# A change to a kernel

A Trainium2 kernel in Tile for eight cores. Each change is traced through the code before it is run; then its result is given, and at the end why.

## The inputs

From the reference program:

~~~python
kernel_name = 'mk_seq_postln_d1_jaxref_r4_91b065'
~~~

The reference program's inputs, by name, type and shape, before any split over the cores:

~~~text
L0_attn_hidden_states: bfloat16 [8, 1024, 256]
L0_attn_Wq: bfloat16 [256, 256]
L0_attn_bq: bfloat16 [256]
L0_attn_Wk: bfloat16 [256, 256]
L0_attn_bk: bfloat16 [256]
L0_attn_Wv: bfloat16 [256, 256]
L0_attn_bv: bfloat16 [256]
L0_attn_Wo: bfloat16 [256, 256]
L0_attn_bo: bfloat16 [256]
L0_ffn_ln1_g: bfloat16 [256]
L0_ffn_ln1_b: bfloat16 [256]
L0_ffn_w1: bfloat16 [1024, 256]
L0_ffn_b1: bfloat16 [1024]
L0_ffn_ln2_g: bfloat16 [1024]
L0_ffn_ln2_b: bfloat16 [1024]
L0_ffn_w2: bfloat16 [256, 1024]
L0_ffn_b2: bfloat16 [256]
~~~

## The kernel

This version passes the check below.

~~~python
from contextlib import ExitStack
import concourse.bass as bass
from concourse import mybir
from concourse.libnrt import (
    PhysicalAddress,
    get_dma_mask_from_physical,
    logical_to_physical_core_id,
)
ACT = mybir.ActivationFunctionType
ALU = mybir.AluOpType
AX = mybir.AxisListType
ENG = mybir.EngineType
BF16 = mybir.dt.bfloat16
F32 = mybir.dt.float32
EPS = 1e-5
CORES = ("core_a", "core_b", "hbm")
def input_shard_spec():
    return {
        "L0_attn_hidden_states": (CORES, None, None),
        "L0_ffn_w1": (CORES, None),
        "L0_ffn_w2": (None, CORES),
        "L0_ffn_ln2_g": (CORES,),
        "L0_ffn_ln2_b": (CORES,),
    }
def kernel(tc, ins, outs):
    nc = tc.nc
    out = outs[0]
    x = ins["L0_attn_hidden_states"]
    PE, DVE, SC, GP = nc.tensor, nc.vector, nc.scalar, nc.gpsimd
    with ExitStack() as ctx:
        cst = ctx.enter_context(tc.tile_pool(name="cst", bufs=1))
        ps_mm = ctx.enter_context(tc.tile_pool(name="psmm", bufs=8, space=bass.MemoryType.PSUM))
        def T(shape, dt, name):
            return cst.tile(shape, dt, name=name)
        def mm():
            return ps_mm.tile([128, 512], F32, name="mmps", tag="mm")
        def tpt():
            return ps_mm.tile([128, 2, 512], BF16, name="tpps", tag="mm")
        po_t = mm
        CHUNKS = [(t, 1) for t in range(8)]
        NCH = len(CHUNKS)
        recv = [T([128, 8, n * 256], BF16, "recv%d" % k) for k, (_, n) in enumerate(CHUNKS)]
        sc_all = T([128, 8, 2], F32, "sc_all")
        t1_all = T([128, 8, 2, 128], BF16, "t1_all")
        t2c = T([128, 8, 258], BF16, "t2c")
        DVE.memset(t2c[:, :, 256:257], 1.0 / 1024.0)
        DVE.memset(t2c[:, :, 257:258], -1.0 / 1024.0)
        p4_all = T([128, 8, 4], F32, "p4_all")
        shared = [sc_all[:], t1_all[:], t2c[:], p4_all[:]] + [r[:] for r in recv]
        ctx.enter_context(tc.manual_schedule())
        cc = ctx.enter_context(
            tc.collective(replica_groups=[list(range(8))], shared_outs=shared, sems=4 + NCH))
        sem_sc, sem_t1, sem_t2, sem_p4 = cc.sems[0:4]
        sem_o = cc.sems[4:]
        def peer(arm, r):
            base = arm.logical - arm.logical % 8
            phys = logical_to_physical_core_id(base + r, arm.node_id_4)
            return PhysicalAddress.from_phys(phys, node_id=arm.node_id_4), phys
        def push(arm, dst, src, sem, r):
            pa, phys = peer(arm, r)
            mask = get_dma_mask_from_physical(arm.pa.phys, phys)
            cc.remote_dma(dst, src, remote_sem=sem, pid=pa.pnc, routing_id=pa.rid, dma_engine_mask=mask)
            return bin(mask).count("1")
        def push_all(arm, dst, src, sem):
            near, far = [], []
            cross = 0
            for d in range(8):
                pa, phys = peer(arm, d)
                mask = get_dma_mask_from_physical(arm.pa.phys, phys)
                one = bass.Dst(dst, rid=pa.rid, pnc=pa.pnc, write_sem=sem.sem)
                if mask == 0xFFFF:
                    near.append(one)
                else:
                    far.append(one)
                    cross |= mask
            assert len(near) == 4 and len(far) == 4 and bin(cross).count("1") == 8
            cc.remote_dma_fused([
                bass.RemoteDMATransfer(dma_engine_mask=0xFFFF & ~cross, src=bass.Src(src), dsts=near),
                bass.RemoteDMATransfer(dma_engine_mask=cross, src=bass.Src(src), dsts=far),
            ])
        x_sb = T([128, 8, 256], BF16, "x_sb")
        xv = x[0, :, :].rearrange("(p t) d -> p t d", t=8)
        wn = {nm: T([128, 2, 256], BF16, nm + "_n") for nm in ("Wk", "Wv", "Wq", "Wo")}
        wsh = T([128, 512], BF16, "wsh")
        def wload(eng, nm):
            eng.dma_start(wn[nm][:], ins["L0_attn_" + nm][:, :].rearrange("(c p) d -> p c d", p=128))
        warm = T([128, 128], BF16, "warm")
        DVE.memset(warm[:], 0.0)
        bpad = T([128, 256], BF16, "bpad")
        DVE.memset(bpad[:], 0.0)
        off = {}
        vrowa = T([128, 128], BF16, "vrowa")
        DVE.memset(vrowa[:], 0.0)
        vrowb = T([128, 128], BF16, "vrowb")
        DVE.memset(vrowb[:], 0.0)
        bvrow = T([128, 256], BF16, "bvrow")
        DVE.memset(bvrow[:], 0.0)
        def rows(dst, eng, lst):
            r0 = 0
            for nm, n in lst:
                eng.dma_start(dst[r0:r0 + n, :], ins[nm][:].rearrange("(c p) -> c p", p=128))
                off[nm] = r0
                r0 += n
        wload(nc.scalar, "Wk")
        nc.sync.dma_start(x_sb[:, 0:2, :], xv[:, 0:2, :])
        nc.sync.dma_start(bpad[0:1, :], ins["L0_attn_bk"][:].unsqueeze(0))
        nc.scalar.dma_start(wsh[:, 256:512].rearrange("p (c h) -> p c h", c=2),
                            ins["L0_ffn_w2"][:, :].rearrange("(c p) h -> p c h", p=128))
        nc.sync.dma_start(wsh[:, 0:256], ins["L0_ffn_w1"][:, :])
        nc.sync.dma_start(x_sb[:, 2:4, :], xv[:, 2:4, :])
        nc.sync.dma_start(x_sb[:, 4:6, :], xv[:, 4:6, :])
        nc.sync.dma_start(x_sb[:, 6:8, :], xv[:, 6:8, :])
        rows(vrowa, nc.sync, [("L0_attn_bq", 2)])
        bo_b = T([128, 256], BF16, "bo_b")
        nc.sync.dma_start(bo_b[:], ins["L0_attn_bo"][:].partition_broadcast(128))
        wload(nc.sync, "Wq")
        nc.sync.dma_start(bvrow[0:1, :], ins["L0_attn_bv"][:].unsqueeze(0))
        wload(nc.sync, "Wv")
        wload(nc.sync, "Wo")
        rows(vrowb, nc.sync, [("L0_ffn_ln2_g", 1), ("L0_ffn_ln2_b", 1), ("L0_ffn_b2", 2), ("L0_ffn_ln1_g", 2),
                              ("L0_ffn_ln1_b", 2), ("L0_ffn_b1", 8)])
        SC.preload_act_table_set("natural_log_exp_and_others")
        ones = T([128, 128], BF16, "ones")
        DVE.memset(ones[:], 1.0)
        ones_f = T([128, 128], F32, "ones_f")
        DVE.memset(ones_f[:], 1.0)
        eps6 = T([128, 1], F32, "eps6")
        DVE.memset(eps6[:], 1e-6)
        inv1024 = T([128, 1], BF16, "inv1024")
        DVE.memset(inv1024[:], 1.0 / 1024.0)
        ident = T([128, 128], BF16, "ident")
        GP.memset(ident[:], 0.0)
        GP.affine_select(out=ident[:], in_=ident[:], compare_op=ALU.not_equal, fill=1.0, base=0,
                         pattern=[[-1, 128]], channel_multiplier=1)
        hm8 = T([128, 8], BF16, "hm8")
        GP.memset(hm8[:], 1.0)
        GP.affine_select(out=hm8[:], in_=hm8[:], compare_op=ALU.is_ge, fill=0.0, base=0,
                         pattern=[[-16, 8]], channel_multiplier=1)
        GP.affine_select(out=hm8[:], in_=hm8[:], compare_op=ALU.is_ge, fill=0.0, base=15,
                         pattern=[[16, 8]], channel_multiplier=-1)
        dsel = T([128, 1152], BF16, "dsel")
        DVE.memset(dsel[:], 0.0)
        wkT = T([128, 2, 256], BF16, "wkT")
        wvT = T([128, 2, 256], BF16, "wvT")
        wqT = T([128, 2, 256], BF16, "wqT")
        woT = T([128, 2, 256], BF16, "woT")
        xT = T([128, 2, 1024], BF16, "xT")
        k_sb = T([128, 8, 256], BF16, "k_sb")
        q_sb = T([128, 2, 1024], BF16, "q_sb")
        tps = {}
        def wt_pe(nm):
            tps[nm] = tpt()
            for dc in range(2):
                for c in range(2):
                    PE.transpose(tps[nm][:, dc, c * 128:(c + 1) * 128], wn[nm][:, c, dc * 128:(dc + 1) * 128], ident[:])
        def wo_pe():
            tps["Wo"] = mm()
            for dc in range(2):
                for c in range(2):
                    PE.matmul(tps["Wo"][:, dc * 256:(dc + 1) * 256], wn["Wo"][:, c, dc * 128:(dc + 1) * 128],
                              cmat[:, c, :], start=(c == 0), stop=(c == 1))
        def wo_cp(eng):
            copy(eng, woT[:].rearrange("p g d -> p (g d)"), tps["Wo"][:])
        mps = {}
        mbo = T([128, 1], F32, "mbo")
        mean = T([128, 8], F32, "mean")
        nm16 = T([128, 8], F32, "nm16")
        nmean = T([128, 8], F32, "nmean")
        vs = T([128, 8], F32, "vs")
        inv256 = T([128, 1], BF16, "inv256")
        DVE.memset(inv256[:], 1.0 / 256.0)
        bojunk = T([128, 256], BF16, "bojunk")
        VSC = (1.0 + EPS) ** 0.5 / 16.0
        def bo_mean():
            SC.activation(bojunk[:], bo_b[:], ACT.Copy, scale=1.0 / 256.0, accum_out=mbo[:])
        def x_mean(pr):
            if not mps:
                mps[0] = mm()
            for t in (2 * pr, 2 * pr + 1):
                for dc in range(2):
                    PE.matmul(mps[0][:, t:t + 1], xT[:, dc, t * 128:(t + 1) * 128], inv256[:],
                              start=(dc == 0), stop=(dc == 1))
        def mean_cp():
            DVE.tensor_scalar(mean[:], mps[0][:, 0:8], mbo[:], None, ALU.add)
        def mean_neg():
            GP.tensor_scalar(nm16[:], mean[:], -VSC, None, ALU.mult)
            GP.tensor_scalar(nmean[:], mean[:], -1.0, None, ALU.mult)
        def wt_cp(nm, dst, ev):
            copy(ev, dst[:], tps[nm][:, :, 0:256])
        def xt_pe(pr):
            tps[pr] = tpt()
            for tt in range(2):
                for dc in range(2):
                    PE.transpose(tps[pr][:, dc, tt * 128:(tt + 1) * 128],
                                 x_sb[:, pr * 2 + tt, dc * 128:(dc + 1) * 128], ident[:])
        def xt_cp(pr, ev):
            copy(ev, xT[:, :, pr * 256:(pr + 1) * 256], tps[pr][:, :, 0:256])
        kps, fr, fe = {}, {}, {}
        seen = {}
        def acc(key, total):
            seen[key] = seen.get(key, 0) + 1
            return dict(start=seen[key] == 1, stop=seen[key] == total, skip_group_check=True)
        def kt(pr):
            if pr not in kps:
                kps[pr] = mm()
            return kps[pr]
        def k_bias(pr):
            for tt in range(2):
                PE.matmul(kt(pr)[:, tt * 256:(tt + 1) * 256], ones[:], bpad[:], **acc(("k", pr), 6))
        def k_half(pr, tt):
            t = pr * 2 + tt
            sl = slice(t * 128, (t + 1) * 128)
            o = kt(pr)[:, tt * 256:(tt + 1) * 256]
            for dc in range(2):
                PE.matmul(o, xT[:, dc, sl], wkT[:, dc, :], **acc(("k", pr), 6))
        def f_exp(key):
            fe[key] = T([128, 512], BF16, "fe%s" % str(key).replace(", ", "_").strip("()"))
            SC.activation(fe[key][:], fr[key][0][:], ACT.Exp, scale=fr[key][1])
        def k_relu(pr, eng=SC):
            r = T([128, 512], F32, "frk%d" % pr)
            if eng is SC:
                SC.activation(r[:], kps[pr][:], ACT.Relu, scale=-1.0)
            else:
                DVE.tensor_scalar(r[:], kps[pr][:], 0.0, None, ALU.min)
            fr[pr] = (r, -1.0 if eng is SC else 1.0)
        def k_max(pr):
            DVE.scalar_tensor_tensor(out=k_sb[:, pr * 2:pr * 2 + 2, :].rearrange("p t d -> p (t d)"), in0=kps[pr][:],
                                     scalar=1.0, in1=fe[pr][:], op0=ALU.add, op1=ALU.max)
        hps = mm()
        ksps = mm()
        def h_acc(t):
            for g in range(2):
                PE.matmul(ksps[:, g:g + 1], k_sb[:, t, g * 128:(g + 1) * 128], ones[:, 0:1],
                          **acc("ks", 16))
            for c in range(2):
                PE.matmul(hps[:, c * 256:(c + 1) * 256], x_sb[:, t, c * 128:(c + 1) * 128], k_sb[:, t, :],
                          **acc("h", 16))
        qps = {}
        def q_proj(n, g):
            pq = mm()
            qps[n, g] = pq
            ns = slice(n * 512, (n + 1) * 512)
            gs = slice(g * 128, (g + 1) * 128)
            for dc in range(2):
                PE.matmul(pq[:], wqT[:, dc, gs], xT[:, dc, ns], start=(dc == 0), stop=(dc == 1))
        def q_relu(n, g, eng=SC):
            r = T([128, 512], F32, "frq%d%d" % (n, g))
            p = qps[n, g]
            if eng is SC:
                SC.activation(r[:], p[:], ACT.Relu, scale=-1.0, bias=nbq[:, g:g + 1])
            else:
                DVE.tensor_scalar(r[:], p[:], bq[:, g:g + 1], 0.0, ALU.add, ALU.min)
            fr[n, g] = (r, -1.0 if eng is SC else 1.0)
        def q_max(n, g):
            DVE.scalar_tensor_tensor(out=q_sb[:, g, n * 512:(n + 1) * 512], in0=qps[n, g][:], scalar=bq1[:, g:g + 1],
                                     in1=fe[n, g][:], op0=ALU.add, op1=ALU.max)
        absum = T([128, 2], F32, "absum")
        junk = T([128, 256], BF16, "junk")
        sc_send = T([128, 2], F32, "sc_send")
        cmat = T([128, 2, 256], BF16, "cmat")
        hm = T([128, 8, 16], BF16, "hm")
        hmf = hm[:].rearrange("p a b -> p (a b)")
        emat = T([128, 4, 16, 16], BF16, "emat")
        emv = emat[:].rearrange("p c (g b) i -> p c g (b i)", g=2)
        nhalf = T([128, 8], F32, "nhalf")
        cola = T([128, 4], F32, "cola")
        colb = T([128, 16], F32, "colb")
        nbq = T([128, 2], F32, "nbq")
        bq1 = T([128, 2], F32, "bq1")
        bq = cola[:, 0:2]
        ksb = T([128, 2], BF16, "ksb")
        krow = T([128, 256], BF16, "krow")
        DVE.memset(krow[:], 0.0)
        xb = T([128, 8, 256], BF16, "xb")
        lnb = T([128, 1], BF16, "lnb")
        def col(nm, i=0, n=1):
            return colb[:, off[nm] + i:off[nm] + i + n]
        h_sb = T([128, 2, 256], BF16, "h_sb")
        kvm = T([128, 2, 128], BF16, "kvm")
        m_sb = T([128, 2, 256], BF16, "m_sb")
        qn = T([128, 2, 1024], BF16, "qn")
        s2 = T([128, 2], F32, "s2")
        delta = T([128, 2], F32, "delta")
        thr = T([128, 2], F32, "thr")
        nthr = T([128, 2], F32, "nthr")
        gd = T([128, 1], F32, "gd")
        thi = T([128, 512], BF16, "thi")
        tlo = T([128, 512], BF16, "tlo")
        tq = T([128, 512], BF16, "tq")
        t1s = T([128, 2, 128], BF16, "t1s")
        t2s = T([128, 256], BF16, "t2s")
        t2raw = T([128, 256], BF16, "t2raw")
        p4s = T([128, 4], F32, "p4s")
        hn = T([128, 8, 256], BF16, "hn")
        xc = T([128, 8, 256], F32, "xc")
        hT = T([128, 2, 1024], BF16, "hT")
        rin = T([128, 2, 8], F32, "rin")
        rr = T([128, 2, 8], F32, "rr")
        rho = T([128, 8], F32, "rho")
        s4 = T([128, 4], F32, "s4")
        ccol = T([128, 4], BF16, "ccol")
        crow = T([128, 256], F32, "crow")
        t2f = T([128, 256], BF16, "t2f")
        py = {}
        sc4 = T([128, 4, 2], F32, "sc4")
        sc2 = T([128, 2, 2], F32, "sc2")
        def scales(k):
            if k == 0:
                GP.tensor_tensor(out=sc4[:], in0=sc_all[:, 0:4, :], in1=sc_all[:, 4:8, :], op=ALU.add)
                GP.tensor_tensor(out=sc2[:], in0=sc4[:, 0:2, :], in1=sc4[:, 2:4, :], op=ALU.add)
                GP.tensor_tensor(out=s2[:], in0=sc2[:, 0, :], in1=sc2[:, 1, :], op=ALU.add)
                GP.tensor_scalar(thr[:], s2[:], 0.5 / 262144.0, 0.5e-5, ALU.mult, ALU.max)
            elif k == 1:
                GP.tensor_scalar(nthr[:], s2[:], -0.5 / 262144.0, -0.5e-5, ALU.mult, ALU.min)
            else:
                GP.tensor_scalar(delta[:], s2[:], 1.0 / 262144.0, 1e-5, ALU.mult, ALU.max)
        def quant(i, step, eng=GP):
            sl = slice(i * 256, (i + 1) * 256)
            w = wsh[:, sl]
            if step == 0:
                eng.tensor_scalar(thi[:, sl], w, thr[:, i:i + 1], None, ALU.is_gt)
            elif step == 1:
                eng.tensor_scalar(tlo[:, sl], w, nthr[:, i:i + 1], None, ALU.is_lt)
            else:
                eng.tensor_tensor(out=tq[:, sl], in0=thi[:, sl], in1=tlo[:, sl], op=ALU.subtract)
        dns, lns, zs, zbs = {}, {}, {}, {}
        def den(n):
            dns[n] = mm()
            k = 0
            for g in range(2):
                for c in range(4):
                    o = c * 256 + g * 128
                    PE.matmul(dns[n][:, 0:128], dsel[:, o:o + 128], q_sb[:, g, (n * 4 + c) * 128:(n * 4 + c + 1) * 128],
                              start=(k == 0), stop=(k == 7))
                    k += 1
        def z_ln(n):
            lns[n] = T([128, 128], F32, "lnz%d" % n)
            SC.activation(lns[n][:], dns[n][:, 0:128], ACT.Ln, bias=eps6[:])
        def z_exp(n):
            zs[n] = T([128, 128], BF16, "zz%d" % n)
            SC.activation(zs[n][:], lns[n][:], ACT.Exp, scale=-1.0)
        def z_add(n):
            lns[n] = T([128, 128], F32, "zr%d" % n)
            DVE.tensor_scalar(lns[n][:], dns[n][:, 0:128], 1e-6, None, ALU.add)
        def z_rec(n):
            DVE.reciprocal(out=lns[n][:], in_=lns[n][:])
        def z_cp(n, eng=None):
            zs[n] = T([128, 128], BF16, "zc%d" % n)
            (eng or DVE).tensor_copy(zs[n][:], lns[n][:])
        def zb(n, pr):
            zbs[n, pr] = mm()
            for g in range(2):
                for cc_ in range(2):
                    o = g * 256 + cc_ * 128
                    PE.matmul(zbs[n, pr][:, o:o + 128], emv[:, pr * 2 + cc_, g, :], zs[n][:], start=True, stop=True)
        def qn_mul(n, pr):
            ns = slice(n * 512 + pr * 256, n * 512 + (pr + 1) * 256)
            DVE.tensor_tensor(out=qn[:, :, ns], in0=q_sb[:, :, ns],
                              in1=zbs[n, pr][:].rearrange("p (g t) -> p g t", g=2), op=ALU.mult)
        def x_bo(t, eng=GP):
            eng.tensor_tensor(out=xb[:, t, :], in0=x_sb[:, t, :], in1=bo_b[:], op=ALU.add)
        def y_pre(pr):
            if pr not in py:
                py[pr] = mm()
            PE.matmul(py[pr][:], ident[:], xb[:, pr * 2:pr * 2 + 2, :].rearrange("p t d -> p (t d)"),
                      **acc(("y", pr), 5))
        def y_mm(t):
            if t // 2 not in py:
                py[t // 2] = mm()
            o = py[t // 2][:, (t % 2) * 256:(t % 2 + 1) * 256]
            for g in range(2):
                PE.matmul(o, qn[:, g, t * 128:(t + 1) * 128], m_sb[:, g, :], **acc(("y", t // 2), 5))
        def yt(t):
            return py[t // 2][:, (t % 2) * 256:(t % 2) * 256 + 256]
        yjunk = [T([128, 256], BF16, "yjunk%d" % t) for t in range(8)]
        def y_var(t):
            SC.activation(yjunk[t][:], yt(t), ACT.Square, scale=VSC, bias=nm16[:, t:t + 1], accum_out=vs[:, t:t + 1])
        nmr = T([128, 8], F32, "nmr")
        hts = {}
        def ht_pe(p, dc, n=2):
            hts[p, dc] = tpt()
            for i in range(n):
                PE.transpose(hts[p, dc][:, 0, i * 128:(i + 1) * 128], hn[:, p * 2 + i, dc * 128:(dc + 1) * 128], ident[:])
        def ht_cp(p, dc, eng, n=2):
            o = hT[:, dc, p * 256:p * 256 + n * 128]
            if eng is SC:
                SC.activation(o, hts[p, dc][:, 0, 0:n * 128], ACT.Identity,
                              scale=col("L0_ffn_ln1_g", dc), bias=col("L0_ffn_ln1_b", dc))
            else:
                DVE.tensor_scalar(o, hts[p, dc][:, 0, 0:n * 128], col("L0_ffn_ln1_g", dc), col("L0_ffn_ln1_b", dc),
                                  ALU.mult, ALU.add)
        def y_nmr(a, b, eng=GP):
            eng.tensor_tensor(out=nmr[:, a:b], in0=nmean[:, a:b], in1=rr[:, 1, a:b], op=ALU.mult)
        def y_norm(t, eng=None):
            if eng is SC:
                SC.activation(hn[:, t, :], yt(t), ACT.Identity, scale=rr[:, 1, t:t + 1], bias=nmr[:, t:t + 1])
            else:
                DVE.tensor_scalar(hn[:, t, :], yt(t), mean[:, t:t + 1], rr[:, 1, t:t + 1], ALU.subtract, ALU.mult)
        def r_pow(a, b):
            GP.tensor_tensor(out=rr[:, 1, a:b], in0=rin[:, 1, a:b], in1=nhalf[:, 0:b - a], op=ALU.pow)
        def rin1(a, b, eng=DVE):
            eng.tensor_scalar(rin[:, 1, a:b], vs[:, a:b], EPS * EPS, None, ALU.add)
        def rin0(a, b, eng=DVE):
            eng.tensor_scalar(rin[:, 0, a:b], vs[:, a:b], 1.0 / (1.0 + EPS), EPS, ALU.mult, ALU.add)
        def rho0(a, b):
            GP.tensor_tensor(out=rr[:, 0, a:b], in0=rin[:, 0, a:b], in1=nhalf[:, 0:b - a], op=ALU.pow)
        def rho1(a, b):
            GP.tensor_tensor(out=rho[:, a:b], in0=rin[:, 1, a:b], in1=rr[:, 1, a:b], op=ALU.mult)
        def rho2(a, b):
            GP.tensor_tensor(out=rho[:, a:b], in0=rho[:, a:b], in1=rr[:, 0, a:b], op=ALU.mult)
        def x1_mul(t, eng=GP):
            if eng is DVE:
                DVE.tensor_scalar(xc[:, t, :], hn[:, t, :], rho[:, t:t + 1], None, ALU.mult)
            elif eng is SC:
                SC.activation(xc[:, t, :], hn[:, t, :], ACT.Copy, scale=rho[:, t:t + 1])
            else:
                GP.tensor_tensor(out=xc[:, t, :], in0=hn[:, t, :], in1=rho[:, t:t + 1].to_broadcast([128, 256]),
                                 op=ALU.mult)
        def x1_add(t, eng=GP):
            eng.tensor_tensor(out=xc[:, t, :], in0=xc[:, t, :], in1=crow[:], op=ALU.add)
        def x1_res(t):
            DVE.scalar_tensor_tensor(out=xc[:, t, :], in0=hn[:, t, :], scalar=rho[:, t:t + 1], in1=crow[:],
                                     op0=ALU.mult, op1=ALU.add)
        gT = T([128, 8, 1024], BF16, "gT")
        g2 = T([128, 8, 1024], BF16, "g2")
        osb = [T([128, n * 256], BF16, "osb%d" % k) for k, (_, n) in enumerate(CHUNKS)]
        nv = T([128, 8], F32, "nv")
        rs = T([128, 8], F32, "rs")
        sz = T([128, 8], F32, "sz")
        rf = T([128, 8], F32, "rf")
        pfs = {}
        def f1(a, b, j):
            pfs[a, j] = mm()
            for dc in range(2):
                PE.matmul(pfs[a, j][:, 0:b - a], t1_all[:, j, dc, :], hT[:, dc, a:b], start=(dc == 0), stop=(dc == 1))
        def gelu(a, b, j):
            SC.activation(gT[:, j, a:b], pfs[a, j][:, 0:b - a], ACT.Gelu, scale=delta[:, 0:1],
                          bias=col("L0_ffn_b1", j))
        def gsq(a, b, j, eng):
            if eng is SC:
                SC.activation(g2[:, j, a:b], gT[:, j, a:b], ACT.Square)
            else:
                eng.tensor_tensor(out=g2[:, j, a:b], in0=gT[:, j, a:b], in1=gT[:, j, a:b], op=ALU.mult)
        po = {}
        def f2(t, j):
            if t not in po:
                po[t] = mm()
            PE.matmul(po[t][:, 0:258], gT[:, j, t * 128:(t + 1) * 128], t2c[:, j, 0:258],
                      **acc(("o", t), 16))
        def f2s(t, js):
            if t not in po:
                po[t] = mm()
            for j in js:
                PE.matmul(po[t][:, 258:259], g2[:, j, t * 128:(t + 1) * 128], t2c[:, j, 256:257],
                          **acc(("o", t), 16))
        zt = {}
        for t in range(8):
            zt[t] = T([128, 257], F32, "zt_%d" % t)
            DVE.memset(zt[t][:, 256:257], 16.0 * EPS ** 0.5)
        def t_nv(t):
            DVE.tensor_scalar(nv[:, t:t + 1], po[t][:, 256:257], po[t][:, 257:258], po[t][:, 258:259],
                              ALU.mult, ALU.add)
        def t_rs(a, b):
            GP.tensor_tensor(out=rs[:, a:b], in0=vv[:, a:b], in1=nhalf[:, 0:b - a], op=ALU.pow)
        vv = T([128, 8], F32, "vv")
        def t_vv(a, b, eng=DVE):
            eng.tensor_scalar(vv[:, a:b], nv[:, a:b], EPS, EPS, ALU.add, ALU.max)
        def t_z(t):
            DVE.scalar_tensor_tensor(out=zt[t][:, 0:256], in0=po[t][:, 0:256], scalar=rs[:, t:t + 1], in1=xc[:, t, :],
                                     op0=ALU.mult, op1=ALU.add)
        def t_sq(t, eng):
            c = slice(t, t + 1)
            if eng is SC:
                jk = T([128, 257], F32, "jkt%d" % t)
                SC.activation(jk[:], zt[t][:], ACT.Square, scale=0.0625, accum_out=sz[:, c])
            else:
                jk = T([128, 256], F32, "jkv%d" % t)
                DVE.tensor_tensor_reduce(out=jk[:], in0=zt[t][:, 0:256], in1=zt[t][:, 0:256], scale=1.0 / 256.0,
                                         scalar=EPS, op0=ALU.mult, op1=ALU.add, accum_out=sz[:, c])
        def t_rf(*ts):
            c = slice(ts[0], ts[-1] + 1)
            GP.tensor_tensor(out=rf[:, c], in0=sz[:, c], in1=nhalf[:, 0:len(ts)], op=ALU.pow)
        def t_c(t, eng):
            k = [i for i, (a, n) in enumerate(CHUNKS) if a <= t < a + n][0]
            o = osb[k][:, (t - CHUNKS[k][0]) * 256:(t - CHUNKS[k][0] + 1) * 256]
            if eng is SC:
                SC.activation(o, zt[t][:, 0:256], ACT.Copy, scale=rf[:, t:t + 1])
            else:
                eng.tensor_scalar(o, zt[t][:, 0:256], rf[:, t:t + 1], None, ALU.mult)
        ov = out[:, :, :].rearrange("r (p t) d -> p r t d", t=8)
        def ship(k):
            t0, n = CHUNKS[k]
            ts = slice(t0, t0 + n)
            for arm in tc.SwitchCoreId([ENG.Pool, ENG.SP], n=256):
                r = arm.logical % 8
                if r:
                    push(arm, recv[k][:, r, :], osb[k][:], sem_o[k], 0)
                else:
                    cc.wait_entry_barrier(synchronizes=[recv[k][:]])
                    nc.sync.dma_start(ov[:, 0, ts, :], osb[k][:].rearrange("p (t d) -> p t d", t=n))
                    total = sum(bin(get_dma_mask_from_physical(peer(arm, s)[1], arm.pa.phys)).count("1")
                                for s in range(1, 8))
                    cc.wait_inc(sem_o[k], total, acquire=[recv[k][:]])
                    nc.sync.dma_start(ov[:, 1:8, ts, :], recv[k][:, 1:8, :].rearrange("p r (t d) -> p r t d", t=n))
        pt = {}
        def pe_pa():
            pt["pa"] = mm()
            PE.matmul(pt["pa"][:, 0:2], ones_f[:], absum[:], start=True, stop=True)
        def pe_tpv():
            pt["tpv"] = tpt()
            PE.transpose(pt["tpv"][:, 0, 0:128], vrowa[:], ident[:])
        def pe_t1():
            pt["t1"] = tpt()
            for dc in range(2):
                PE.transpose(pt["t1"][:, dc, 0:128], tq[:, dc * 128:(dc + 1) * 128], ident[:])
        def pe_colb():
            pt["colb"] = tpt()
            PE.transpose(pt["colb"][:, 0, 0:128], vrowb[:], ident[:])
        def pe_pkr():
            pt["pkr"] = mm()
            for g in range(2):
                PE.matmul(pt["pkr"][0:1, g * 128:(g + 1) * 128], ksb[:, g:g + 1], ident[:], start=True, stop=True)
        def pe_pkv():
            pt["pkv"] = mm()
            for g in range(2):
                gs = slice(g * 128, (g + 1) * 128)
                for dc in range(2):
                    PE.matmul(pt["pkv"][:, gs], wvT[:, dc, gs], h_sb[:, dc, gs], start=(dc == 0), stop=False)
                PE.matmul(pt["pkv"][:, gs], bvrow[:, gs], krow[:, gs], start=False, stop=True)
        def kvmask():
            for g in range(2):
                DVE.tensor_tensor(out=kvm[:, g, :], in0=pt["pkv"][:, g * 128:(g + 1) * 128], in1=hmf, op=ALU.mult)
        def pe_pm():
            pt["pm"] = mm()
            for g in range(2):
                PE.matmul(pt["pm"][:, g * 256:(g + 1) * 256], kvm[:, g, :], woT[:, g, :], start=True, stop=True)
        def pe_p2():
            pt["p2"] = mm()
            for c in range(2):
                PE.matmul(pt["p2"][:, 0:256], tq[:, 256 + c * 128:256 + (c + 1) * 128], cmat[:, c, :],
                          start=(c == 0), stop=(c == 1))
        def pe_pp1():
            if "pp" not in pt:
                pt["pp"] = mm()
            for c in range(2):
                PE.matmul(pt["pp"][:, c:c + 1], t2raw[:, c * 128:(c + 1) * 128], lnb[:], start=True, stop=True)
        def pe_pp2():
            if "pp" not in pt:
                pt["pp"] = mm()
            for c in range(2):
                PE.matmul(pt["pp"][:, 2 + c:3 + c], t2s[:, c * 128:(c + 1) * 128], inv1024[:], start=True, stop=True)
        def pe_pb(qi):
            if "pb" not in pt:
                pt["pb"] = mm()
            for c in range(2):
                PE.matmul(pt["pb"][:, qi * 256:(qi + 1) * 256],
                          ccol[:, qi * 2 + c:qi * 2 + c + 1].to_broadcast([128, 128]), cmat[:, c, :],
                          start=(c == 0), stop=(c == 1))
        def dummy(n):
            if "keep" not in pt:
                pt["keep"] = mm()
            for _ in range(n):
                PE.matmul(pt["keep"][:, 0:128], warm[:], warm[:], start=True, stop=True)
        def warm_up(n):
            w_ = mm()
            for _ in range(n):
                PE.matmul(w_[:, 0:128], warm[:], warm[:], start=True, stop=True)
        def copy(eng, o, i_):
            if eng is SC:
                SC.copy(o, i_)
            else:
                eng.tensor_copy(o, i_)
        def h_cp(eng):
            copy(eng, h_sb[:].rearrange("p c d -> p (c d)"), hps[:])
        def m_cp(eng):
            copy(eng, m_sb[:].rearrange("p g d -> p (g d)"), pt["pm"][:])
        def krow_cp(eng):
            copy(eng, krow[0:1, :], pt["pkr"][0:1, 0:256])
        def t1_cp(eng):
            copy(eng, t1s[:], pt["t1"][:, :, 0:128])
        def colb_cp(eng):
            copy(eng, colb[:], pt["colb"][:, 0, 0:16])
        def t2raw_cp(eng):
            copy(eng, t2raw[:], pt["p2"][:, 0:256])
        def crow_cp(eng):
            copy(eng, crow[:], pt["pb"][:, 0:256])
        def make_emat():
            DVE.tensor_copy(emat[:], ident[:].rearrange("p (c r) -> p c r", r=32)[:, :, 0:16].unsqueeze(3)
                            .to_broadcast([128, 4, 16, 16]))
        def make_cmat():
            GP.memset(cmat[:], -1.0 / 256.0)
            for c in range(2):
                GP.affine_select(out=cmat[:, c, :], in_=cmat[:, c, :], compare_op=ALU.not_equal,
                                 fill=1.0 - 1.0 / 256.0, base=c * 128, pattern=[[-1, 256]], channel_multiplier=1)
        def make_hm():
            GP.tensor_copy(hm[:], hm8[:].unsqueeze(2).to_broadcast([128, 8, 16]))
        def w_abs(i):
            SC.activation(junk[:], wsh[:, i * 256:(i + 1) * 256], ACT.Abs, accum_out=absum[:, i:i + 1])
        def make_dsel():
            DVE.tensor_tensor(
                out=dsel[:].rearrange("p (c r) -> p c r", r=288)[:, :, 0:272]
                .rearrange("p c (g s) -> p c g s", g=2)[:, :, :, 0:8],
                in0=hm8[:].unsqueeze(1).unsqueeze(1).to_broadcast([128, 4, 2, 8]),
                in1=ksps[:, 0:2].unsqueeze(1).unsqueeze(3).to_broadcast([128, 4, 2, 8]), op=ALU.mult)
        def t2s_scale(eng):
            if eng is SC:
                SC.activation(t2s[:], pt["p2"][:, 0:256], ACT.Identity, scale=gd[:])
            else:
                DVE.tensor_scalar(t2s[:], pt["p2"][:, 0:256], gd[:], None, ALU.mult)
        def send_sc():
            for arm in tc.SwitchCoreId([ENG.Pool], n=256):
                push_all(arm, sc_all[:, arm.logical % 8, :], sc_send[:], sem_sc)
            cc.wait_inc(sem_sc, 64, acquire=[sc_all[:]])
        def send_t1():
            for arm in tc.SwitchCoreId([ENG.Pool], n=256):
                push_all(arm, t1_all[:, arm.logical % 8, :, :], t1s[:], sem_t1)
            cc.wait_inc(sem_t1, 64, acquire=[t1_all[:]])
        def send_p4():
            for arm in tc.SwitchCoreId([ENG.Pool], n=256):
                push_all(arm, p4_all[:, arm.logical % 8, :], p4s[:], sem_p4)
            cc.wait_inc(sem_p4, 64, acquire=[p4_all[:]])
        def send_t2():
            for arm in tc.SwitchCoreId([ENG.Pool], n=256):
                push_all(arm, t2c[:, arm.logical % 8, 0:256], t2f[:], sem_t2)
            cc.wait_inc(sem_t2, 64, acquire=[t2c[:]])
        def sum_p4():
            DVE.tensor_reduce(out=s4[:], in_=p4_all[:].rearrange("p r f -> p f r"), op=ALU.add, axis=AX.X)
        def ccol_a():
            DVE.scalar_tensor_tensor(out=ccol[:, 0:2], in0=s4[:, 0:2], scalar=delta[:, 1:2],
                                     in1=col("L0_ffn_b2", 0, 2), op0=ALU.mult, op1=ALU.add)
        def ccol_b():
            DVE.tensor_copy(ccol[:, 2:4], s4[:, 2:4])
        def make_t2f():
            DVE.tensor_tensor(out=t2f[:], in0=t2s[:], in1=pt["pb"][:, 256:512], op=ALU.subtract)
        make_hm()
        make_cmat()
        make_emat()
        w_abs(0)
        warm_up(2)
        warm_up(17)
        xt_pe(0)
        k_bias(0)
        xt_cp(0, DVE)
        k_bias(3)
        wt_pe("Wk")
        wt_cp("Wk", wkT, DVE)
        w_abs(1)
        k_bias(1)
        xt_pe(1)
        x_bo(1, GP)
        pe_pa()
        k_half(0, 1)
        xt_cp(1, DVE)
        DVE.tensor_copy(sc_send[:], pt["pa"][:, 0:2])
        bo_mean()
        xt_pe(2)
        k_half(0, 0)
        xt_pe(3)
        x_bo(5, DVE)
        xt_cp(2, DVE)
        k_bias(2)
        x_bo(7, DVE)
        send_sc()
        k_relu(0, SC)
        xt_cp(3, DVE)
        GP.memset(nhalf[:], -0.5)
        wt_pe("Wq")
        wt_cp("Wq", wqT, DVE)
        k_half(2, 1)
        f_exp(0)
        pe_tpv()
        k_half(2, 0)
        k_half(1, 1)
        k_relu(2, SC)
        x_bo(0, GP)
        k_half(1, 0)
        scales(0)
        q_proj(0, 0)
        scales(1)
        k_relu(1, SC)
        quant(0, 0, GP)
        quant(0, 1, GP)
        quant(0, 2, GP)
        x_bo(4, DVE)
        DVE.tensor_copy(cola[:], pt["tpv"][:, 0, 0:4])
        k_max(0)
        k_half(3, 1)
        k_half(3, 0)
        q_proj(0, 1)
        f_exp(2)
        q_relu(0, 0, DVE)
        h_acc(1)
        h_acc(0)
        k_max(2)
        quant(1, 0, DVE)
        f_exp(1)
        wt_pe("Wv")
        quant(1, 1, GP)
        k_relu(3, SC)
        h_acc(5)
        q_proj(1, 0)
        f_exp(3)
        f_exp((0, 0))
        DVE.tensor_scalar(nbq[:], cola[:, 0:2], -1.0, None, ALU.mult)
        k_max(1)
        q_relu(0, 1, SC)
        q_relu(1, 0, SC)
        DVE.tensor_scalar(bq1[:], cola[:, 0:2], 1.0, None, ALU.add)
        f_exp((0, 1))
        h_acc(2)
        pe_t1()
        h_acc(3)
        k_max(3)
        h_acc(6)
        h_acc(4)
        pe_colb()
        t1_cp(DVE)
        x_bo(6, DVE)
        h_acc(7)
        q_max(0, 0)
        make_dsel()
        DVE.tensor_copy(ksb[:], ksps[:, 0:2])
        wo_pe()
        pe_pkr()
        colb_cp(DVE)
        q_max(0, 1)
        wt_cp("Wv", wvT, DVE)
        x_bo(2, GP)
        x_mean(1)
        scales(2)
        f_exp((1, 0))
        den(0)
        h_cp(SC)
        q_max(1, 0)
        krow_cp(SC)
        x_bo(3, GP)
        DVE.tensor_copy(lnb[:], col("L0_ffn_ln2_b"))
        DVE.tensor_tensor(out=gd[:], in0=col("L0_ffn_ln2_g"), in1=delta[:, 1:2], op=ALU.mult)
        wo_cp(SC)
        z_ln(0)
        pe_pkv()
        z_exp(0)
        q_proj(1, 1)
        kvmask()
        quant(1, 2, GP)
        q_relu(1, 1, SC)
        pe_p2()
        zb(0, 0)
        pe_pm()
        m_cp(SC)
        x_mean(0)
        t2raw_cp(DVE)
        qn_mul(0, 0)
        x_mean(3)
        x_mean(2)
        zb(0, 1)
        y_pre(0)
        t2s_scale(SC)
        y_mm(0)
        y_mm(1)
        mean_cp()
        qn_mul(0, 1)
        pe_pp1()
        pe_pp2()
        f_exp((1, 1))
        send_t1()
        y_pre(1)
        mean_neg()
        y_mm(3)
        DVE.tensor_copy(p4s[:], pt["pp"][:, 0:4])
        q_max(1, 1)
        y_mm(2)
        y_var(0)
        y_var(1)
        rin1(0, 2, DVE)
        send_p4()
        y_var(3)
        y_var(2)
        warm_up(8)
        den(1)
        y_pre(3)
        y_pre(2)
        r_pow(0, 2)
        rin1(2, 4, GP)
        y_nmr(0, 2, GP)
        r_pow(2, 4)
        z_ln(1)
        sum_p4()
        rin0(0, 2, DVE)
        rho1(0, 4)
        rin0(2, 4, GP)
        y_nmr(2, 4, GP)
        rho0(0, 4)
        ccol_a()
        ccol_b()
        pe_pb(1)
        y_norm(0)
        pe_pb(0)
        z_exp(1)
        y_norm(1)
        ht_pe(0, 1)
        ht_cp(0, 1, SC)
        ht_pe(0, 0)
        y_norm(3)
        rho2(0, 4)
        zb(1, 0)
        zb(1, 1)
        ht_cp(0, 0, DVE)
        f1(0, 256, 0)
        y_norm(2, SC)
        qn_mul(1, 0)
        ht_pe(1, 0)
        make_t2f()
        SC.preload_act_table_set("gelu_and_others")
        send_t2()
        ht_pe(1, 1)
        ht_cp(1, 0, DVE)
        ht_cp(1, 1, DVE)
        crow_cp(DVE)
        y_mm(4)
        y_mm(5)
        f1(0, 512, 5)
        y_var(5)
        y_var(4)
        f1(256, 512, 0)
        qn_mul(1, 1)
        gelu(0, 512, 5)
        rin1(4, 6, DVE)
        f1(0, 512, 7)
        y_mm(6)
        r_pow(4, 6)
        f1(0, 512, 4)
        f1(0, 512, 6)
        x1_res(1)
        f1(0, 512, 1)
        gelu(256, 512, 0)
        f1(0, 512, 2)
        gelu(0, 512, 7)
        gsq(0, 512, 5, DVE)
        f1(0, 512, 3)
        gelu(0, 512, 6)
        f2(0, 5)
        y_nmr(4, 6, DVE)
        x1_res(2)
        gelu(0, 512, 1)
        y_norm(4)
        y_norm(5)
        gsq(0, 512, 6, DVE)
        x1_res(0)
        rin0(4, 6, GP)
        f2(0, 6)
        gsq(0, 512, 1, DVE)
        f2(1, 7)
        gelu(0, 256, 0)
        f2(0, 7)
        ht_pe(2, 1)
        gelu(0, 512, 3)
        ht_pe(2, 0)
        f2(0, 1)
        x1_res(3)
        y_mm(7)
        ht_cp(2, 0, DVE)
        gelu(0, 512, 2)
        ht_cp(2, 1, DVE)
        f2(0, 0)
        f2(1, 0)
        gelu(0, 512, 4)
        f2(1, 1)
        f2(0, 3)
        f2(1, 3)
        f2(1, 6)
        gsq(0, 512, 7, GP)
        f2(1, 5)
        f2(1, 2)
        f2(0, 2)
        y_var(7)
        y_var(6)
        gsq(0, 512, 3, DVE)
        gsq(0, 512, 2, DVE)
        f2(3, 0)
        gsq(0, 512, 4, DVE)
        f2(2, 7)
        f1(512, 768, 2)
        f2(1, 4)
        gsq(0, 512, 0, GP)
        f2s(0, range(8))
        f2(0, 4)
        t_nv(0)
        f2s(1, range(8))
        f1(512, 768, 0)
        f1(512, 768, 7)
        f2(2, 1)
        f2(2, 0)
        f2s(3, range(8))
        gelu(512, 768, 2)
        t_nv(1)
        f2s(2, range(8))
        f2(3, 3)
        rin1(6, 8, GP)
        f2(2, 5)
        r_pow(6, 8)
        f2(3, 2)
        t_vv(0, 2, DVE)
        t_rs(0, 2)
        f2(3, 7)
        rin0(6, 8, DVE)
        rho1(4, 8)
        rho0(4, 8)
        rho2(4, 8)
        f2(3, 5)
        f1(512, 768, 3)
        f2(3, 4)
        f2(2, 3)
        gelu(512, 768, 7)
        y_nmr(6, 8, DVE)
        f2(3, 1)
        gsq(512, 768, 2, DVE)
        y_norm(6, SC)
        f2(3, 6)
        y_norm(7, SC)
        f2(2, 2)
        f2(2, 6)
        f2(2, 4)
        t_z(0)
        t_z(1)
        t_sq(0, SC)
        ht_pe(3, 0)
        t_sq(1, DVE)
        t_nv(3)
        f1(512, 768, 6)
        ht_pe(3, 1)
        f1(512, 768, 1)
        gelu(512, 768, 0)
        f1(512, 768, 4)
        t_rf(0, 1)
        gelu(512, 768, 3)
        t_nv(2)
        ht_cp(3, 0, SC)
        gsq(512, 768, 7, DVE)
        f2(5, 7)
        t_vv(2, 4, DVE)
        f1(512, 768, 5)
        f2(5, 3)
        t_rs(2, 4)
        t_c(1, DVE)
        ht_cp(3, 1, DVE)
        f2(4, 7)
        gelu(512, 768, 6)
        gelu(512, 768, 4)
        t_c(0, DVE)
        f1(768, 1024, 1)
        gelu(512, 768, 5)
        ship(1)
        f2(4, 6)
        f1(768, 1024, 5)
        gsq(512, 768, 0, GP)
        t_z(3)
        gelu(512, 768, 1)
        t_z(2)
        f2(4, 0)
        f1(768, 1024, 6)
        t_sq(2, SC)
        gsq(512, 768, 6, SC)
        gsq(512, 768, 5, DVE)
        gsq(512, 768, 4, GP)
        f2(4, 1)
        ship(0)
        gsq(512, 768, 3, SC)
        f2(5, 6)
        f2(4, 5)
        f2(5, 4)
        t_sq(3, DVE)
        f2(5, 5)
        x1_res(5)
        f2(5, 0)
        t_rf(2, 3)
        f2(5, 1)
        f2(4, 2)
        x1_res(6)
        gelu(768, 1024, 6)
        x1_mul(7, GP)
        gsq(512, 768, 1, DVE)
        t_c(2, DVE)
        f2(5, 2)
        f2(4, 3)
        gelu(768, 1024, 5)
        t_c(3, DVE)
        f2s(5, range(8))
        t_nv(5)
        f2(4, 4)
        gelu(768, 1024, 1)
        f2s(4, range(8))
        ship(2)
        f1(768, 1024, 7)
        gelu(768, 1024, 7)
        t_nv(4)
        f1(768, 1024, 3)
        t_vv(4, 6, DVE)
        x1_add(7, GP)
        t_rs(4, 6)
        gsq(768, 1024, 5, GP)
        f2(6, 1)
        gelu(768, 1024, 3)
        f1(768, 1024, 0)
        f2(7, 1)
        f2(7, 6)
        gsq(768, 1024, 1, DVE)
        f2(6, 7)
        f1(768, 1024, 2)
        x1_res(4)
        f1(768, 1024, 4)
        f2(6, 3)
        f2(7, 7)
        f2(6, 5)
        f2(7, 3)
        ship(3)
        gsq(768, 1024, 6, DVE)
        gelu(768, 1024, 0)
        gsq(768, 1024, 7, DVE)
        gelu(768, 1024, 2)
        gelu(768, 1024, 4)
        t_z(4)
        f2(6, 6)
        gsq(768, 1024, 0, DVE)
        gsq(768, 1024, 3, GP)
        f2(6, 0)
        f2(7, 0)
        f2(7, 5)
        t_sq(4, DVE)
        gsq(768, 1024, 2, SC)
        f2(6, 4)
        f2(6, 2)
        t_z(5)
        t_rf(4)
        t_sq(5, SC)
        gsq(768, 1024, 4, DVE)
        f2s(6, range(8))
        f2s(7, range(8))
        t_c(4, DVE)
        f2(7, 4)
        f2(7, 2)
        warm_up(14)
        t_nv(6)
        t_vv(6, 7, DVE)
        t_rf(5)
        ship(4)
        t_nv(7)
        t_rs(6, 7)
        t_vv(7, 8, DVE)
        t_z(6)
        t_sq(6, DVE)
        t_c(5, SC)
        t_rs(7, 8)
        t_z(7)
        ship(5)
        t_rf(6)
        t_sq(7, SC)
        t_rf(7)
        t_c(6, DVE)
        t_c(7, SC)
        ship(6)
        ship(7)
~~~

## The check

Each version is built for the chip and then run in the instruction-level simulator with its race detector on. The run must end, and the outputs must be finite and agree with the reference within bounds. A version can fail by a data race, a semaphore race, a deadlock, NaN or inf, wrong values, a read of memory that it has not written, or a refusal by the build. The simulator fills memory that was never written with NaN and refuses most reads of bytes that still belong to an earlier tile. Tile gives a tile its slot at its first write; tiles of one tag take their slots in the order in which the code first writes them, while other ready work may be reordered; a deadlock over slots is found when the kernel is built. The race detector takes semaphore waits and drains, with what follows from them, as order. Queue order serves between TensorE's matmuls and transposes, except in the row-tile case below; on another engine it does not order a compute instruction's write after an earlier compute instruction's read, whatever the distance. It also counts as data races, when nothing orders them, two engines on one PSUM bank and 32-partition quadrant, reads included; two matmuls from different row tiles of one tiling mode into one bank and quadrant; and two Pool instructions in which different Q7 cores both read or both write the same 16 partitions, the cores being counted from each operand's start partition. A wait on an engine's compute instruction covers its earlier compute instructions. Most reads of SBUF or PSUM bytes last written under another tensor's name are refused, padding included.

## Change 1, to the kernel above

~~~diff
--- before.py
+++ after.py
@@ -88,6 +88,7 @@
         DVE.memset(warm[:], 0.0)
         bpad = T([128, 256], BF16, "bpad")
         DVE.memset(bpad[:], 0.0)
+        DVE.memset(bpad[32:33, :], 1.0)
         off = {}
         vrowa = T([128, 128], BF16, "vrowa")
         DVE.memset(vrowa[:], 0.0)
@@ -213,19 +214,19 @@
             o = kt(pr)[:, tt * 256:(tt + 1) * 256]
             for dc in range(2):
                 PE.matmul(o, xT[:, dc, sl], wkT[:, dc, :], **acc(("k", pr), 6))
+        xe, mn = {}, {}
         def f_exp(key):
             fe[key] = T([128, 512], BF16, "fe%s" % str(key).replace(", ", "_").strip("()"))
-            SC.activation(fe[key][:], fr[key][0][:], ACT.Exp, scale=fr[key][1])
-        def k_relu(pr, eng=SC):
-            r = T([128, 512], F32, "frk%d" % pr)
-            if eng is SC:
-                SC.activation(r[:], kps[pr][:], ACT.Relu, scale=-1.0)
-            else:
-                DVE.tensor_scalar(r[:], kps[pr][:], 0.0, None, ALU.min)
-            fr[pr] = (r, -1.0 if eng is SC else 1.0)
-        def k_max(pr):
-            DVE.scalar_tensor_tensor(out=k_sb[:, pr * 2:pr * 2 + 2, :].rearrange("p t d -> p (t d)"), in0=kps[pr][:],
-                                     scalar=1.0, in1=fe[pr][:], op0=ALU.add, op1=ALU.max)
+            SC.activation(fe[key][:], mn[key][:], ACT.Exp)
+        def f_min(key, eng=DVE):
+            mn[key] = T([128, 512], BF16, "mn%s" % str(key).replace(", ", "_").strip("()"))
+            eng.tensor_scalar(mn[key][:], xe[key][:], 1.0, -1.0, ALU.min, ALU.add)
+        def k_ev(pr, eng=SC):
+            xe[pr] = T([128, 512], BF16, "xek%d" % pr)
+            copy(eng, xe[pr][:], kps[pr][:])
+        def k_max(pr, eng=DVE):
+            eng.tensor_tensor(out=k_sb[:, pr * 2:pr * 2 + 2, :].rearrange("p t d -> p (t d)"), in0=xe[pr][:],
+                              in1=fe[pr][:], op=ALU.max)
         hps = mm()
         ksps = mm()
         def h_acc(t):
@@ -243,17 +244,14 @@
             gs = slice(g * 128, (g + 1) * 128)
             for dc in range(2):
                 PE.matmul(pq[:], wqT[:, dc, gs], xT[:, dc, ns], start=(dc == 0), stop=(dc == 1))
-        def q_relu(n, g, eng=SC):
-            r = T([128, 512], F32, "frq%d%d" % (n, g))
-            p = qps[n, g]
+        def q_ev(n, g, eng=SC):
+            xe[n, g] = T([128, 512], BF16, "xeq%d%d" % (n, g))
             if eng is SC:
-                SC.activation(r[:], p[:], ACT.Relu, scale=-1.0, bias=nbq[:, g:g + 1])
+                SC.activation(xe[n, g][:], qps[n, g][:], ACT.Identity, bias=bq1[:, g:g + 1])
             else:
-                DVE.tensor_scalar(r[:], p[:], bq[:, g:g + 1], 0.0, ALU.add, ALU.min)
-            fr[n, g] = (r, -1.0 if eng is SC else 1.0)
-        def q_max(n, g):
-            DVE.scalar_tensor_tensor(out=q_sb[:, g, n * 512:(n + 1) * 512], in0=qps[n, g][:], scalar=bq1[:, g:g + 1],
-                                     in1=fe[n, g][:], op0=ALU.add, op1=ALU.max)
+                DVE.tensor_scalar(xe[n, g][:], qps[n, g][:], bq1[:, g:g + 1], None, ALU.add)
+        def q_max(n, g, eng=DVE):
+            eng.tensor_tensor(out=q_sb[:, g, n * 512:(n + 1) * 512], in0=xe[n, g][:], in1=fe[n, g][:], op=ALU.max)
         absum = T([128, 2], F32, "absum")
         junk = T([128, 256], BF16, "junk")
         sc_send = T([128, 2], F32, "sc_send")
@@ -661,7 +659,8 @@
         k_bias(2)
         x_bo(7, DVE)
         send_sc()
-        k_relu(0, SC)
+        k_ev(0, SC)
+        f_min(0, DVE)
         xt_cp(3, DVE)
         GP.memset(nhalf[:], -0.5)
         wt_pe("Wq")
@@ -671,59 +670,64 @@
         pe_tpv()
         k_half(2, 0)
         k_half(1, 1)
-        k_relu(2, SC)
+        k_ev(2, SC)
+        f_min(2, DVE)
         x_bo(0, GP)
         k_half(1, 0)
         scales(0)
         q_proj(0, 0)
         scales(1)
-        k_relu(1, SC)
+        k_ev(1, SC)
+        f_min(1, DVE)
         quant(0, 0, GP)
         quant(0, 1, GP)
         quant(0, 2, GP)
         x_bo(4, DVE)
         DVE.tensor_copy(cola[:], pt["tpv"][:, 0, 0:4])
-        k_max(0)
+        DVE.tensor_scalar(bq1[:], cola[:, 0:2], 1.0, None, ALU.add)
+        k_max(0, DVE)
         k_half(3, 1)
         k_half(3, 0)
         q_proj(0, 1)
         f_exp(2)
-        q_relu(0, 0, DVE)
+        q_ev(0, 0, DVE)
+        f_min((0, 0), DVE)
         h_acc(1)
         h_acc(0)
-        k_max(2)
+        k_max(2, DVE)
         quant(1, 0, DVE)
         f_exp(1)
         wt_pe("Wv")
         quant(1, 1, GP)
-        k_relu(3, SC)
+        k_ev(3, SC)
+        f_min(3, DVE)
         h_acc(5)
         q_proj(1, 0)
         f_exp(3)
         f_exp((0, 0))
-        DVE.tensor_scalar(nbq[:], cola[:, 0:2], -1.0, None, ALU.mult)
-        k_max(1)
-        q_relu(0, 1, SC)
-        q_relu(1, 0, SC)
-        DVE.tensor_scalar(bq1[:], cola[:, 0:2], 1.0, None, ALU.add)
+        k_max(1, DVE)
+        q_ev(0, 1, SC)
+        f_min((0, 1), DVE)
+        q_ev(1, 0, SC)
+        f_min((1, 0), DVE)
         f_exp((0, 1))
         h_acc(2)
         pe_t1()
         h_acc(3)
-        k_max(3)
+        k_max(3, DVE)
         h_acc(6)
         h_acc(4)
         pe_colb()
         t1_cp(DVE)
         x_bo(6, DVE)
         h_acc(7)
-        q_max(0, 0)
+        q_max(0, 0, DVE)
         make_dsel()
         DVE.tensor_copy(ksb[:], ksps[:, 0:2])
         wo_pe()
         pe_pkr()
         colb_cp(DVE)
-        q_max(0, 1)
+        q_max(0, 1, DVE)
         wt_cp("Wv", wvT, DVE)
         x_bo(2, GP)
         x_mean(1)
@@ -731,7 +735,7 @@
         f_exp((1, 0))
         den(0)
         h_cp(SC)
-        q_max(1, 0)
+        q_max(1, 0, DVE)
         krow_cp(SC)
         x_bo(3, GP)
         DVE.tensor_copy(lnb[:], col("L0_ffn_ln2_b"))
@@ -743,7 +747,8 @@
         q_proj(1, 1)
         kvmask()
         quant(1, 2, GP)
-        q_relu(1, 1, SC)
+        q_ev(1, 1, SC)
+        f_min((1, 1), DVE)
         pe_p2()
         zb(0, 0)
         pe_pm()
@@ -768,7 +773,7 @@
         mean_neg()
         y_mm(3)
         DVE.tensor_copy(p4s[:], pt["pp"][:, 0:4])
-        q_max(1, 1)
+        q_max(1, 1, DVE)
         y_mm(2)
         y_var(0)
         y_var(1)
~~~

### Trace

**Step 1. The hunks in order.**
- Hunk 1 adds `DVE.memset(bpad[32:33, :], 1.0)`: row 32 of a [128,256] BF16 tile.
- Hunk 2 replaces `k_relu` and the old `k_max` with `k_ev` (PSUM to BF16 tile `xek*`), `f_min` (tile `mn*`), a new `f_exp` reading `mn`, and an SBUF-only `k_max`.
- Hunk 3 replaces `q_relu` by `q_ev` (tile `xeq*`, adds `bq1`), and makes `q_max` SBUF-only.
- The remaining hunks change the call list: `k_ev` and `q_ev` at the old relu places, each followed by `f_min`; the write of `bq1` moves up to directly after `cola`; the write of `nbq` goes. Tag "mm" (8 PSUM slots) is touched through the time at which `kps` and `qps` are freed. No collective semaphore changes.

**Step 2. Is the bias matmul still the right sum?** `PE.matmul(kt(pr)[:, ...], ones[:], bpad[:], ...)` contracts over 128 partitions with all-ones weights. Row 0 holds bk, row 32 holds 1.0, and the others hold 0 from `DVE.memset(bpad[:], 0.0)`. Each output element gets bk + 1, so `kps` is K+1, where K includes the bias. `bpad` has no other reader than `k_bias`, so the extra 1 leaks nowhere else. The counts stay at 6 per pair: two bias matmuls and four from two `k_half` calls. The first `k_bias` matmul carries start and clears the bank's bits; the second, on columns 256 to 511, finds clear bits and overwrites, as the Trainium skill's PSUM page describes for one group opener per bank.

**Step 3. Can row 32 be overwritten or read early?** The zero memset of all rows comes before the row-32 memset in the text, on the same engine, and Tile tracks that write-after-write. The DMA writes `bpad[0:1, :]` only, which is disjoint from row 32. `k_bias(0)` comes far later and reads the whole tile, so it depends on both memsets and the DMA. A start at partition 32 with one partition is a quadrant boundary, and 1.0 is exact in BF16.

**Step 4. Algebra on K.** `k_ev` gives xe = K+1. `f_min` passes 1.0, -1.0 with `ALU.min, ALU.add`, giving min(K+1,1)-1 = min(K,0). `f_exp` with default scale gives exp(min(K,0)). `k_max` takes max(K+1, exp(min(K,0))).
Samples: K=2 gives max(3,1)=3. K=-1 gives max(0,0.368)=0.368. K=0 gives 1. The old code computed exp(-relu(-K)) and max(K+1, that), which is the same function. The old relu carried sign scale -1; the new mn carries its own sign, and the scale is dropped consistently.

**Step 5. Algebra on Q.** `q_ev` adds `bq1`, which is bq+1, to the raw projection, on SC by `ACT.Identity, bias=bq1[:, g:g + 1]` and on DVE by `ALU.add`. The result is Q+1, then the same path. `q_proj` carries no bias row, so 1 is added once. Both columns g=0 and g=1 of `bq1` come from `cola[:, 0:2]`.

**Step 6. Does BF16 rounding spoil the values?** The old intermediate was F32; the new xe is BF16. For K slightly below 0, xe lies in [0.5,1) with error at most 2^-9, and mn adds at most about 2^-9 when it is near -1. Then exp has a relative error of a few tenths of a percent, the size of the rounding of `k_sb` and `q_sb`, which were BF16 already. For K>0 xe rounds once, as the old output did. A strongly negative K loses more relative precision, but its feature is small. K is summed over 1024 tokens, and the attention output is added to x, so this noise is slight. The bound is not printed, so a little doubt stays.

**Step 7. Is each new tile written before it is read?** Call order for pair 0: `k_ev(0)`, `f_min(0)`, `f_exp(0)`, `k_max(0)`, `h_acc(1)`. Pair 2: `k_ev(2)`, `f_min(2)`, `f_exp(2)`, `k_max(2)`, `h_acc(5)`. Pair 1: `k_ev(1)`, `f_min(1)`, `f_exp(1)`, `k_max(1)`, `h_acc(2)`. Pair 3: `k_ev(3)`, `f_min(3)`, `f_exp(3)`, `k_max(3)`, `h_acc(6)`.
For (0,0), `q_ev` on DVE and `f_min` come before `f_exp((0, 0))`. For (0,1) and (1,0) both precede their exps; (1,1) likewise, with `q_max(1, 1)` after `f_exp((1, 1))` and before `den(1)`. Every [128,512] tile is written in full.

**Step 8. `bq1` and the dropped names.** `cola` is copied from `pt["tpv"]`, then `bq1` is written on the next line; the first reader is `q_ev(0, 0, DVE)`, later. The same-engine read after write needs a wait or an explicit drain for the race detector, and Tile tracks it through the tile. SC reads of `bq1` at `q_ev(0, 1, SC)` are cross-engine and tracked too. `nbq`, `bq` and `fr` remain named but have no reader, so no unwritten read arises. `copy` is defined below `k_ev` but is bound before any call.

**Step 9. Could the PSUM slots deadlock?** The order of first writes under "mm" is unchanged. The last reader of `kps[0]` was `k_max(0)` and is now `k_ev(0)`, earlier in the text; for `qps[1,1]` it moves from `q_max(1, 1)` to `q_ev(1, 1)`. Every changed release moves earlier, so no allocation waits on anything newer than before.

**Step 10. Do the queues wait in a circle?** `f_min(0)` sits on DVE ahead of `xt_cp(3, DVE)`, so DVE stalls for SC's `k_ev(0)`, which needs `k_half(0, 0)` and `k_half(0, 1)`; those need `xt_cp(0)` and `wt_cp("Wk")`, all earlier. `f_min((1, 0), DVE)` waits for `q_ev(1, 0)` and thus `q_proj(1, 0)`, which precedes it. `f_min((1, 1))` waits for `q_proj(1, 1)`, also earlier. All dependencies point backwards in one text order, so there is only lost time.

**Step 11. Races and banks.** Each `kps` bank is now read once, by SC, and the DVE read of it is gone; `qps[0,0]` is read by DVE only. The PE write before and the reuse after are ordered by tracked dependencies. Each `xe`, `mn`, `fe` region is written once, so no write follows an earlier read.

**Step 12. Legality and space.** `k_max` and `q_max` take two SBUF BF16 inputs starting at partition 0, so the differing-quadrant hang cannot arise. Copy, Identity and Exp are already used under the loaded set. Eight F32 tiles of 2048 B are replaced by sixteen BF16 tiles of 1024 B: 16384 B both ways. Names such as `mn0_0`, `mn0`, `xek0` and `xeq00` do not collide.

**Step 13. Weighing.** No fault was found. The riskiest new access is the row-32 constant inside `k_bias`, closed by its place between the zero memset and a DMA limited to `bpad[0:1, :]`. Residual risk is BF16 accuracy. The forecast is that this version should pass.

Verdict before the run: it passes the check (chance of passing: 92 in 100).

### Result

The version passed the check.

## Why change 1 passed

A near version read memory that it had not written, or went out of bounds:

~~~text
concourse.bass_interp.WorkerFailure: Worker process crashed during simulation: 1 (exit code 1), 2 (exit code 1), 3 (exit code 1), 4 (exit code 1), 5 (exit code 1), 6 (exit code 1), 7 (exit code 1), 8 (exit code 1)
Worker 1 raised RuntimeError: Attempt to read data for sbuf tensor bq1_204 (id: 60) accessed memory that's uninitialized
(The other workers' errors are in this exception's `raised`, and on stderr.)
~~~

From that version to this one:

~~~diff
--- before.py
+++ after.py
@@ -685,4 +685,5 @@
         x_bo(4, DVE)
         DVE.tensor_copy(cola[:], pt["tpv"][:, 0, 0:4])
+        DVE.tensor_scalar(bq1[:], cola[:, 0:2], 1.0, None, ALU.add)
         k_max(0, DVE)
         k_half(3, 1)
@@ -710,5 +711,4 @@
         q_ev(1, 0, SC)
         f_min((1, 0), DVE)
-        DVE.tensor_scalar(bq1[:], cola[:, 0:2], 1.0, None, ALU.add)
         f_exp((0, 1))
         h_acc(2)
~~~

The place most easily broken is `bq1`. In the kernel before the change its first reader was `q_max(0, 0)`, so a write after `q_relu(1, 0, SC)` was early enough. Now `q_ev` reads it: `DVE.tensor_scalar(xe[n, g][:], qps[n, g][:], bq1[:, g:g + 1], None, ALU.add)` and the SC form with `bias=bq1[:, g:g + 1]`. The line `DVE.tensor_scalar(bq1[:], cola[:, 0:2], 1.0, None, ALU.add)` now stands straight after the copy into `cola`, ahead of `q_ev(0, 0, DVE)`.

The near version kept that line after `f_min((1, 0), DVE)`, so `q_ev(0, 0, DVE)`, `q_ev(0, 1, SC)` and `q_ev(1, 0, SC)` were written before it. Its run stopped on "bq1_204 ... accessed memory that's uninitialized". The message names the tensor, not the instruction; likely the reader is `q_ev(0, 0, DVE)`. The deciding rule is that Tile tracks dependencies through the accesses made to a tile so far, in the order in which the code makes them, so a read placed ahead of its only write has no producer to wait for; the check fails a read of memory that has not been written.

The arithmetic also holds: row 32 of `bpad` adds 1 to K once, and `bq1` adds 1 to Q once. Only the tested inputs were run.

On a chip. No chip run of this version is shown, and a pass in the simulator leaves that open.

The trace in hindsight. The forecast was right. Step 8 decided it: it put the `bq1` write directly after `cola` and named `q_ev(0, 0, DVE)` as the first reader, which is what separates this version from the near one. Step 13 nevertheless named the `bpad` row as the riskiest access; that is a ranking, and its facts hold. Recounts agree: 6 matmuls per K pair (two bias, four from two `k_half` calls), 8 × 2048 B = 16 × 1024 B = 16384 B, BF16 error 2^-9 in [0.5, 1). Step 6 left the accuracy open because the bound is not printed; the pass settles it for the inputs tested in the simulator.

To carry over. When a rewrite makes an earlier instruction use a small derived tile such as a bias column, check that the tile's only write stands ahead of its new first reader in the code, not just ahead of the old one.
